# A change to a kernel

A Trainium2 kernel in Tile. Each change is traced through the code before it is run; then its result is given, and at the end why.

## The inputs

From the reference program:

~~~python
kernel_name = 'mk_perceiver_d1_seqx_r2_0d6eca'
~~~

The reference program's inputs, by name, type and shape:

~~~text
x: float32 [1, 256, 512]
ctx_1024: float32 [1, 25088, 512]
L0_xattn_Wq: float32 [512, 512]
L0_xattn_bq: float32 [512]
L0_xattn_Wk: float32 [512, 512]
L0_xattn_bk: float32 [512]
L0_xattn_Wv: float32 [512, 512]
L0_xattn_bv: float32 [512]
L0_attn_w_in: float32 [1536, 512]
L0_attn_kernel_offsets: float32 [16, 16]
L0_attn_kernel_amplitudes: float32 [16, 16]
L0_attn_kernel_sharpness: float32 [16, 16]
L0_ffn_Wg: float32 [512, 8]
L0_ffn_W1: float32 [8, 512, 1024]
L0_ffn_W2: float32 [8, 512, 1024]
L0_ffn_W3: float32 [8, 1024, 512]
~~~

## The kernel

This version passes the check below. Parts that the changes do not touch are left out, as marked.

~~~python
from contextlib import ExitStack
import concourse.bass as bass
import concourse.tile as tile
from concourse import mybir
from concourse._compat import with_exitstack
F32 = mybir.dt.float32
F32R = mybir.dt.float32r
AF = mybir.ActivationFunctionType
ALU = mybir.AluOpType
AX = mybir.AxisListType
PSUM = bass.MemoryType.PSUM
DRAM = bass.MemoryType.DRAM
D = 512
NTOK = 256
NQ = 128
NH = 8
NK = 12544
CB = 512
E = 8
HID = 1024
CAP = 128
NT = E + 1
NM = 256
NREF = 1
SAFE = 2.0**60
NBLK = 29
AH = 16
HD = 32
XSCALE = 0.125
ASCALE = 1.0 / (HD ** 0.5)
EPS = 1e-5
def bias_ap(rep, h, p, p2, more):
    o, base = {0: (1, 127), 1: (0, 128), -1: (0, 127)}[p2 - p]
    row = rep[2 * h + o, 0, :]
    return bass.AP(
        tensor=row.tensor, offset=row.offset + base, ap=[[255, 128], *more, [1, 128]]
    )
def rank_top(nc, pool, lg, tri, mask):
    mine = lg.unsqueeze(2).broadcast_to([128, E, E])
    other = lg.unsqueeze(1).broadcast_to([128, E, E])
    gt = pool.tile([128, E, E], F32, name="ggt", bufs=2)
    nc.vector.tensor_tensor(gt, other, mine, ALU.is_gt)
    eq = pool.tile([128, E, E], F32, name="geq", bufs=2)
    nc.vector.tensor_tensor(eq, other, mine, ALU.is_equal)
    nc.vector.tensor_mul(eq, eq, tri)
    nc.vector.tensor_add(gt, gt, eq)
    rank = pool.tile([128, E], F32, name="grank", bufs=2)
    nc.vector.reduce_sum(rank, gt, axis=AX.X)
    nc.vector.tensor_scalar(mask, rank, 1.5, None, ALU.is_lt)
def combine(nc, pool, lg, mask, comb):
    nm = pool.tile([128, 1], F32, name="gnm", bufs=2)
    nc.vector.tensor_reduce(nm, lg, AX.X, ALU.max, negate=True)
    em = pool.tile([128, E], F32, name="gem", bufs=2)
    nc.scalar.activation(em, lg, AF.Exp, bias=nm)
    nc.vector.tensor_mul(em, em, mask)
    sm = pool.tile([128, 1], F32, name="gsm2", bufs=2)
    nc.vector.reduce_sum(sm, em, axis=AX.X)
    nc.vector.reciprocal(sm, sm)
    nc.vector.tensor_scalar(comb, em, sm, None, ALU.mult)
# ... lines 60 to 67 left out
):
    nc = tc.nc
    out_v = out.rearrange("(i p) c -> i p c", p=2)
    const = ctx.enter_context(tc.tile_pool(name="const", bufs=1))
    fast = ExitStack()
    small = fast.enter_context(tc.tile_pool(name="small", bufs=4))
    dram = ctx.enter_context(tc.tile_pool(name="dram", bufs=2, space=DRAM))
    psp = fast.enter_context(tc.tile_pool(name="psp", bufs=2, space=PSUM))
    aux = {"pool": None, "tag": "av"}
    rawp = fast.enter_context(tc.tile_pool(name="raw", bufs=8))
    blk = fast.enter_context(tc.tile_pool(name="blk", bufs=NBLK))
    def ps_tile(tag, shape=(128, 512)):
        if tag == "pt":
            tag = aux["tag"]
        pool = psp if tag in ("pj", "av") else aux["pool"]
        return pool.tile(list(shape), F32, tag=tag, name=f"ps_{tag}")
    def raw_tile():
        return rawp.tile([128, 512], F32, tag="raw", name="raw")
    def blk_tile(shape=(128, 2, 512), dt=F32R):
        return blk.tile(list(shape), dt, tag="blk", name="blk")
    def r32(ap):
        return ap.bitcast(F32)
    def split(hi, lo, src, eng_hi=None, eng_lo=None):
        (eng_hi or nc.scalar.copy)(hi, src)
        (eng_lo or nc.vector).tensor_sub(lo, src, r32(hi))
    def split_pair(src, eng_hi=None, eng_lo=None):
        t = blk_tile()
        split(t[:, 0, :], t[:, 1, :], src, eng_hi, eng_lo)
        return t[:, 0, :], t[:, 1, :]
    def mm3(ps, lhs, rhs, nk):
        for k in range(nk):
            mm3_step(ps, lhs(k), rhs(k), k == 0, k == nk - 1)
    def mm3_step(ps, lhs, rhs, start, stop):
        (lh, ll), (rh, rl) = lhs, rhs
        for i, (a, b) in enumerate(((lh, rh), (lh, rl), (ll, rh))):
            nc.tensor.matmul(ps, a, b, start=start and i == 0, stop=stop and i == 2)
    tri = const.tile([128, E, E], F32, name="tri")
    lt = const.tile([128, 128], F32, name="lt")
    iota = const.tile([128, CAP], F32, name="iota")
    wg_sb = const.tile([128, 4, E], F32, name="wg_sb")
    ones = const.tile([128, 128], F32, name="ones")
    nc.vector.memset(ones, 1.0)
    bad = const.tile([128, 2], F32, name="bad")
    flag = const.tile([128, 2], mybir.dt.int32, name="flag")
    mhalf = const.tile([128, 1], F32, name="mhalf")
    nc.vector.memset(mhalf, -0.5)
    def layernorm(dst, src):
        st = small.tile([128, nc.vector.BN_STATS_DIM], F32, name="ln_st")
        nc.vector.bn_stats(st, src)
        mv = small.tile([128, nc.vector.BN_AGGR_DIM], F32, name="ln_mv")
        nc.vector.bn_aggr(mv, st)
        ve = small.tile([128, 1], F32, name="ln_ve")
        nc.vector.tensor_scalar(ve, mv[:, 1:2], EPS, None, ALU.add)
        rs = small.tile([128, 1], F32, name="ln_rs")
        nc.gpsimd.tensor_tensor(rs, ve, mhalf, ALU.pow)
        nc.vector.tensor_scalar(dst, src, mv[:, 0:1], rs, ALU.subtract, ALU.mult)
    def turn4(src, tag="pt"):
        pt = ps_tile(tag, (128, 4, 128))
        for c in range(4):
            nc.tensor.transpose(pt[:, c, :], src[:, c * 128 : (c + 1) * 128], ident)
        return pt
    blocks = [(p, t0, min(CB, NK - t0)) for p in range(2) for t0 in range(0, NK, CB)]
    NB = len(blocks)
    xraw = {}
    cx = {}
    def load_chunk(b, c):
        p, t0, n = blocks[b]
        r = raw_tile()
        nc.sync.dma_start(out=r[:, :n], in_=ctxT[p, c * 128 : (c + 1) * 128, t0 : t0 + n])
        xraw[b, c] = r
    def load(b):
        for c in range(4):
            load_chunk(b, c)
    def csplit(b, c, *engs):
        n = blocks[b][2]
        r = xraw.pop((b, c))
        t = blk_tile()
        h, l = t[:, 0, :n], t[:, 1, :n]
        split(h, l, r[:, :n], *engs)
        cx[b, c] = (h, l)
    wraw = {}
    def load_w(nm, src, c):
        wraw[nm, c] = raw_tile()
        nc.sync.dma_start(out=wraw[nm, c], in_=src[c * 128 : (c + 1) * 128, :])
    warm = const.tile([128, 1], F32, name="warm")
# ... lines 153 to 156 left out
    bk_sb = const.tile([128, 4], F32, name="bk_sb")
    nc.sync.dma_start(out=bk_sb, in_=bk)
    x1 = const.tile([128, 2, D], F32, name="x1")
    nc.sync.dma_start(out=x1, in_=x.rearrange("(i p) c -> i p c", p=2))
    ident = const.tile([128, 128], F32, name="ident")
    nc.sync.dma_start(out=ident, in_=ident_d)
    bq_sb = const.tile([128, 4], F32, name="bq_sb")
    nc.sync.dma_start(out=bq_sb, in_=bq)
    ii = const.tile([128, 64], F32, name="ii")
    nc.sync.dma_start(out=ii, in_=ii_d)
    with ExitStack() as xs:
        aux["pool"] = xs.enter_context(tc.tile_pool(name="pss", bufs=1, space=PSUM))
        wp = xs.enter_context(tc.tile_pool(name="xw", bufs=1))
        pp = xs.enter_context(tc.tile_pool(name="pp", bufs=2))
        qd = wp.tile([128, 2, NH, 2, NQ], F32R, name="qd")
# ... lines 172 to 176 left out
        def row_half(g):
            return slice(64 * g, 64 * g + 64)
        def unit_k(b, j):
            n = blocks[b][2]
            s = slice(j * 128, j * 128 + 128)
            ps = ps_tile("pj")
            mm3(ps[:, :n], lambda k: (wk[k][0][:, s], wk[k][1][:, s]), lambda k: cx[b, k], 4)
            return lambda: k_done(ps, b, j)
        def k_done(ps, b, j):
            n = blocks[b][2]
            t = blk_tile()
            for g in range(2):
                r, o = row_half(g), row_half(1 - g)
                bias = bk_sb[r, j : j + 1]
                nc.scalar.activation(t[r, g, :n], ps[r, :n], AF.Identity, bias=bias)
                nc.vector.scalar_tensor_tensor(
                    t[o, g, :n], ps[r, :n], bias, r32(t[r, g, :n]), ALU.add, ALU.subtract
                )
            kt[b, j] = t
        def v_step(ps, b, i, k):
            s = slice(i * 128, i * 128 + 128)
            mm3_step(ps, (cx[b, k][0][:, s], cx[b, k][1][:, s]), wv[k], k == 0, k == 3)
        def v_done(ps, b, i):
            t = blk_tile((128, NH, 2, 64))
            psv = ps.rearrange("t (h d) -> t h d", h=NH)
            split(t[:, :, 0, :], t[:, :, 1, :], psv)
            vt[b, i] = t
        def unit_v(b, i):
            ps = ps_tile("pj")
            for k in range(4):
                v_step(ps, b, i, k)
            return lambda: v_done(ps, b, i)
        def units(b):
            nch = blocks[b][2] // 128
            return [lambda j=j: unit_k(b, j) for j in range(4)] + [
                lambda i=i: unit_v(b, i) for i in range(nch)
            ]
        vps = [ps_tile(t) for t in ("pj", "av", "pj", "av")]
# ... lines 215 to 225 left out
        xn = blk_tile(dt=F32)
        xh = blk_tile((128, 4, NTOK))
        xl = blk_tile((128, 4, NTOK))
# ... lines 229 to 242 left out
            ps = ps_tile("pj", (128, NTOK))
# ... lines 244 to 262 left out
        bias_dram = dram.tile([AH, 2, 256], F32, name="bias_dram", bufs=1)
        bias_rep = dram.tile([AH * 2, 128, 256], F32, name="bias_rep", bufs=1)
        def tisa():
            rel = raw_tile()
            nc.sync.dma_start(out=rel, in_=rel_d.partition_broadcast(128))
            sel = small.tile([128, 2, AH], F32, name="sel", bufs=1)
            nc.sync.dma_start(out=sel, in_=sel_d)
            prm = small.tile([128, 3, 2], F32, name="prm", bufs=1)
            for i, t in enumerate((toff, tamp, tsh)):
                nc.sync.dma_start(
                    out=prm[:, i, :], in_=t.rearrange("(t h) k -> (h k) t", t=2)
                )
            return rel, sel, prm
        def tisa_t(st, t):
            rel, sel, prm = st
            nsh = small.tile([128, 1], F32, name="nsh")
# ... lines 279 to 286 left out
            am = small.tile([128, AH], F32, name="am")
            nc.vector.tensor_scalar(am, sel[:, t, :], prm[:, 1, t : t + 1], None, ALU.mult)
            return am, diff
        def tisa_end(parts):
            psb = ps_tile("av", (AH, 512))
            for t in range(2):
                nc.tensor.matmul(psb, *parts[t], start=(t == 0), stop=(t == 1))
            bsb = raw_tile()[:AH, :]
            nc.vector.tensor_copy(bsb, psb)
            nc.gpsimd.dma_start(out=bias_dram.rearrange("h o m -> h (o m)"), in_=bsb)
            nc.gpsimd.dma_start(
                out=bias_rep,
# ... lines 299 to 305 left out
        def first(b):
            return blocks[b][1] == 0
        def key_max(b):
            p = blocks[b][0]
            mx = small.tile([128, NH], F32, name="mx", bufs=2)
            for j in range(4):
                ps = ps_tile("av", (128, 2, NM))
                k = kt[b, j]
                for g in range(2):
                    for i in range(2):
                        nc.tensor.matmul(
                            ps[:, g, :], qd[:, p, 2 * j + g, i, :], k[:, g, :NM],
                            start=(i == 0), stop=(i == 1),
                        )
                nc.vector.reduce_max(mx[:, 2 * j : 2 * j + 2], ps, axis=AX.X)
            md = dram.tile([NH, NQ], F32, name="md")
            nc.gpsimd.dma_start(out=md.rearrange("h q -> q h"), in_=mx)
            ref[p] = wp.tile([128, NH, NQ], F32, name="ref", bufs=NREF)
            nc.gpsimd.dma_start(out=ref[p], in_=md.partition_broadcast(128))
        def scores(b, j):
# ... lines 326 to 337 left out
            e = pp.tile([128, 4, 2 * NQ], F32, name="e")
# ... lines 339 to 344 left out
        def halves(b, j, e):
            p, t0, n = blocks[b]
            nch = n // 128
            t = pp.tile([128, 4, 2, 2, NQ], F32R, name="ptt")
            ev = e[:, :nch, :].rearrange("t i (h q) -> t i h q", h=2)
            split(t[:, :nch, :, 0, :], t[:, :nch, :, 1, :], ev)
            if first(b) and j == 0:
                lacc[p] = wp.tile([128, NH, NQ], F32, name="lacc")
            l = lacc[p][:, 2 * j : 2 * j + 2, :].rearrange("t h q -> t (h q)")
            u = e[:, 0:2, :]
            if nch == 4:
                u = pp.tile([128, 2, 2 * NQ], F32, name="lsum", bufs=1)
# ... lines 357 to 366 left out
            ps = ps_tile("av", (128, 2, 2 * NQ))
# ... lines 368 to 379 left out
        def add_up(b, j, ps):
            p = blocks[b][0]
            if first(b):
                if j == 0:
                    acc[p] = wp.tile([128, 4, 2, 2 * NQ], F32, name="acc")
                nc.scalar.copy(acc[p][:, j], ps)
            else:
                nc.vector.tensor_add(acc[p][:, j], acc[p][:, j], ps)
        def per_head(ap):
            return ap.unsqueeze(2).broadcast_to([128, NH, 64])
        def heads(ap):
            return ap.rearrange("q (h d) -> q h d", h=NH)
        fin = {}
        def finish_sum(p):
            pl = ps_tile("av", (128, NH))
            for h in range(NH):
                nc.tensor.matmul(
                    pl[:, h : h + 1], lacc[p][:, h, :], ones[:, 0:1], start=True, stop=True
                )
            rl = small.tile([128, NH], F32, name="rl")
            nc.vector.reciprocal(rl, pl)
            fin[p] = rl
            ok = small.tile([128, NH], F32, name="ok")
            nc.vector.tensor_scalar(ok, pl, SAFE, None, ALU.is_le)
            nc.vector.reduce_sum(bad[:, p : p + 1], ok, axis=AX.X)
        def finish(p):
            ps = ps_tile("av")
            for h in range(NH):
                for i in range(2):
                    nc.tensor.matmul(
                        ps[:, h * 64 : h * 64 + 64],
                        acc[p][:, h // 2, h % 2, i * NQ : i * NQ + NQ], ii,
                        start=(i == 0), stop=(i == 1),
                    )
            t = raw_tile()
            nc.vector.tensor_mul(heads(t), heads(ps), per_head(fin.pop(p)))
            nc.vector.tensor_add(x1[:, p, :], x1[:, p, :], t)
        wi = {}
        wi_raw = {}
        sa = {}
        def load_wi(i):
            g, c = divmod(i, 4)
            wi_raw[i] = raw_tile()
            e0 = (0, 2 * D, D)[g]
            nc.sync.dma_start(
                out=wi_raw[i], in_=winT[c * 128 : (c + 1) * 128, e0 : e0 + D]
            )
        def split_wi(i):
            wi[i] = split_pair(wi_raw.pop(i), *((nc.scalar.copy, nc.gpsimd) if i % 2 else ()))
        def pair(g, i):
            return g // 4 * 8 + g % 4 + 4 * i
        def load_bias(i):
            bt = blk_tile((128, 2, 2, 2, 128), F32)
            for p in range(2):
                for p2 in range(2):
                    src = bias_ap(bias_rep, pair(i, 0), p, p2, [[8 * 128 * 256, 2]])
                    nc.sync.dma_start(out=bt[:, :, p, p2, :], in_=src)
            sa["bt", i] = bt
        def sa_norm(p):
            if p == 0:
                sa["xn"] = blk_tile(dt=F32)
            layernorm(sa["xn"][:, p, :], x1[:, p, :])
        def sa_turn(p):
            pt = turn4(sa["xn"][:, p, :])
            t = blk_tile((128, 2, 4, 128))
            split(t[:, 0], t[:, 1], pt)
            sa["x", p] = t
        def sa_proj(p, g):
            t = sa["x", p]
            ps = ps_tile("pj")
            mm3(ps, lambda k: (t[:, 0, k, :], t[:, 1, k, :]), lambda k: wi[4 * g + k], 4)
            if g == 2:
                if p == 0:
                    sa["v"] = blk_tile(dt=F32)
                nc.scalar.copy(sa["v"][:, p, :], ps)
                return
            r = raw_tile()
            if g == 1:
                nc.scalar.mul(r, ps, ASCALE)
            else:
                nc.scalar.copy(r, ps)
            sa["kq", p, g] = r
        def sa_place(p, g):
            pt = turn4(sa.pop(("kq", p, g)))
            s = slice(p * 128, p * 128 + 128)
            h, l = ("kh", "kl") if g == 0 else ("qh", "ql")
            if p == 0:
                sa[h] = blk_tile((128, 4, NTOK))
                sa[l] = blk_tile((128, 4, NTOK))
            split(sa[h][:, :, s], sa[l][:, :, s], pt)
        extra = {}
        def at(b, h, f, *a):
            extra.setdefault((b, h), []).append((f, a))
        def tail_consts():
            nc.sync.dma_start(out=tri, in_=tri_d.partition_broadcast(128))
            nc.sync.dma_start(out=lt, in_=lt_d)
            nc.sync.dma_start(out=iota, in_=iota_d.partition_broadcast(128))
            nc.sync.dma_start(out=wg_sb, in_=wg.rearrange("(c p) e -> p c e", p=128))
# ... lines 478 to 487 left out
        at(NB - 2, 0, sa_norm, 0)
        at(NB - 2, 1, sa_turn, 0)
        for i in range(4):
            at(NB - 2, 0, load_wi, i)
            at(NB - 2, i, split_wi, i)
        for i in range(4, 12):
            at(NB - 2, i // 4, load_wi, i)
            if i < 8:
                at(NB - 1, (i - 4) // 2, split_wi, i)
        for i in range(8):
            at(NB - 1, i // 2, load_bias, i)
        at(NB - 1, 1, sa_proj, 0, 0)
        at(NB - 1, 2, sa_place, 0, 0)
        at(NB - 1, 2, sa_proj, 0, 1)
# ... lines 502 to 530 left out
        add = attend(*pend)
# ... lines 532 to 537 left out
        sa_place(0, 1)
        sa_proj(0, 2)
        sa_turn(1)
        sa_proj(1, 0)
        sa_proj(1, 1)
        sa_place(1, 0)
        sa_place(1, 1)
    with ExitStack() as es:
        aux["pool"] = es.enter_context(tc.tile_pool(name="pst", bufs=2, space=PSUM))
        aux["tag"] = "turn"
        mp = es.enter_context(tc.tile_pool(name="moe", bufs=1))
# ... lines 549 to 559 left out
        def wload(n):
            for t, m, c, g in seq[state["loaded"] : state["loaded"] + n]:
                src = {1: w1, 2: w2, 3: w3}[m]
                cs, gs = slice(c * 128, (c + 1) * 128), slice(g * 512, g * 512 + 512)
                if t < E:
                    src = src[t, cs, gs]
                else:
                    if "top" not in state:
                        state["top"] = nc.values_load(
                            flag[0:1, 1:2], engines=[mybir.EngineType.SP],
                            min_val=0, max_val=E - 1,
                        )
                    src = src[bass.ds(state["top"], 1), cs, gs].rearrange("e p d -> (e p) d")
                r = raw_tile()
                nc.sync.dma_start(out=r, in_=src)
                wrawq.append(r)
            state["loaded"] += n
        def wsplit(n):
            for key in seq[state["split"] : state["split"] + n]:
                i = state["split"]
                wts[key] = split_pair(
                    wrawq.pop(0),
                    nc.vector.tensor_copy if i % 3 == 0 else nc.scalar.copy,
                    nc.gpsimd if i % 2 == 0 else nc.vector,
                )
                state["split"] += 1
                wload(1)
        xf = mp.tile([128, 4, NTOK], F32, name="xf")
        lg = mp.tile([128, 2, E], F32, name="glg")
        mask = mp.tile([128, 2, E], F32, name="mask")
        slot = mp.tile([128, 2, E], F32, name="slot")
        comb = mp.tile([128, 2, E], F32, name="comb")
        sel = mp.tile([128, 2, NT, CAP], F32R, name="gsel")
        selT = mp.tile([128, NT, 2, 128], F32R, name="selT")
        comb2 = mp.tile([128, 2], F32, name="comb2")
        xs = {}
        def route_norm(p):
            if p == 0:
                xs["n"], xs["h"], xs["l"] = blk_tile(dt=F32), blk_tile(), blk_tile()
            layernorm(xs["n"][:, p, :], x1[:, p, :])
        def route_turn(p):
            pt = turn4(xs["n"][:, p, :])
            nc.scalar.copy(xf[:, :, p * 128 : p * 128 + 128], pt)
            split(
                xs["h"][:, p, :], xs["l"][:, p, :], xs["n"][:, p, :],
                nc.vector.tensor_copy, nc.gpsimd,
            )
        def route_rank(p):
            ps = ps_tile("pt", (128, E))
            for c in range(4):
                nc.tensor.matmul(
                    ps, xf[:, c, p * 128 : p * 128 + 128], wg_sb[:, c, :],
                    start=(c == 0), stop=(c == 3),
                )
            nc.vector.tensor_copy(lg[:, p, :], ps)
            rank_top(nc, small, lg[:, p, :], tri, mask[:, p, :])
        def route_slot(p):
            ps = ps_tile("pt", (128, E))
            nc.tensor.matmul(ps, lt, mask[:, p, :], start=True, stop=(p == 0))
            if p == 1:
                nc.tensor.matmul(ps, ones, mask[:, 0, :], start=False, stop=True)
            s = slot[:, p, :]
            nc.vector.scalar_tensor_tensor(s, ps, 1.0, mask[:, p, :], ALU.add, ALU.mult)
            nc.vector.tensor_scalar(s, s, -1.0, None, ALU.add)
        def route_sel(p, tiles):
            for t in tiles:
                nc.vector.tensor_scalar(
                    sel[:, p, t, :], iota, slot[:, p, t : t + 1], None, ALU.is_equal
                )
        def route_comb(p):
            combine(nc, small, lg[:, p, :], mask[:, p, :], comb[:, p, :])
        def route_top():
            ps = ps_tile("pt", (128, E))
            for p in range(2):
                nc.tensor.matmul(ps, ones, mask[:, p, :], start=(p == 0), stop=(p == 1))
            cnt = small.tile([128, E], F32, name="cnt", bufs=1)
            nc.vector.tensor_scalar(cnt, ps, float(E), None, ALU.mult)
            nc.vector.tensor_sub(cnt, cnt, iota[:, :E])
            top = small.tile([128, E], F32, name="top", bufs=1)
            cmax = small.tile([128, 1], F32, name="cmax", bufs=2)
            nc.vector.reduce_max(cmax, cnt, axis=AX.X)
            nc.vector.tensor_scalar(top, cnt, cmax, None, ALU.is_equal)
            topf = small.tile([128, E], F32, name="topf", bufs=1)
            nc.vector.tensor_mul(topf, top, iota[:, :E])
            cmax = small.tile([128, 1], F32, name="cmax", bufs=2)
# ... lines 645 to 647 left out
            tmp = small.tile([128, 2, E], F32, name="gtmp", bufs=1)
            slot2 = small.tile([128, 2], F32, name="slot2", bufs=1)
# ... lines 650 to 658 left out
            over = small.tile([128, 2, E], F32, name="over", bufs=1)
# ... lines 660 to 662 left out
            big = small.tile([128, 1], F32, name="gbig", bufs=1)
            nc.vector.tensor_reduce(big, over, AX.XY, ALU.add)
            out_of = small.tile([128, 1], F32, name="gout", bufs=1)
            nc.vector.reduce_sum(out_of, bad, axis=AX.X)
            nc.vector.tensor_sub(big, big, out_of)
            nc.vector.tensor_scalar(big, big, 2.0 * NH, None, ALU.add)
            tot = ps_tile("pt", (128, 1))
            nc.tensor.matmul(tot, ones, big, start=True, stop=True)
            nc.vector.tensor_copy(flag[:, 0:1], tot)
        with tc.tile_pool(name="sal", bufs=4) as lp:
            lsm = [small.tile([128, AH], F32, name="alsum", bufs=2) for p in range(2)]
            nmx = [small.tile([128, AH], F32, name="anm", bufs=2) for p in range(2)]
            po = {}
            def logits(i):
                p, g = divmod(i, AH // 2)
                ps = ps_tile("s" if i % 2 else "pj", (128, 2, NTOK))
                for j in range(2):
                    h = pair(g, j)
                    r = slice(32 * (h % 4), 32 * (h % 4) + 32)
                    qs = slice(p * 128, p * 128 + 128)
                    q = [sa[n][r, h // 4, qs] for n in ("qh", "ql")]
                    k = [sa[n][r, h // 4, :] for n in ("kh", "kl")]
                    mm3_step(ps[:, j, :], q, k, True, True)
                lt_ = lp.tile([128, 2, NTOK], F32, name="lg")
                for j in range(2):
                    h = pair(g, j)
                    nc.vector.tensor_tensor_reduce(
                        out=lt_[:, j, :], in0=ps[:, j, :],
                        in1=sa["bt", g][:, j, p, :, :].rearrange("q a m -> q (a m)"),
                        scale=-1.0, scalar=3.0e38, op0=ALU.add, op1=ALU.min,
                        accum_out=nmx[p][:, h : h + 1],
                    )
                    nc.scalar.activation(
                        lt_[:, j, :], lt_[:, j, :], AF.Exp, bias=nmx[p][:, h : h + 1],
                        scale=-1.0, accum_out=lsm[p][:, h : h + 1],
                    )
                return lt_
            def weigh(i, lt_):
                pt = turn4(lt_.rearrange("q i m -> q (i m)"))
                t = lp.tile([128, 2, 2, 128], F32, name="aprT", bufs=3)
                cp = nc.scalar.copy if i % 2 else nc.vector.tensor_copy
                cp(t.rearrange("m i a q -> m (i a) q"), pt)
                return t
            def values(i, t):
                p, g = divmod(i, AH // 2)
                if g == 0:
                    po[p] = ps_tile("av")
                for j in range(2):
                    hs = slice(pair(g, j) * HD, (pair(g, j) + 1) * HD)
                    for a in range(2):
                        nc.tensor.matmul(
                            po[p][:, hs], t[:, j, a, :], sa["v"][:, a, hs],
                            start=(a == 0), stop=(a == 1),
                        )
            def sa_done(p):
                rl = small.tile([128, AH], F32, name="arl", bufs=2)
                nc.vector.reciprocal(rl, lsm[p])
                t = lp.tile([128, AH, HD], F32, name="afin", bufs=1)
                nc.vector.tensor_mul(
                    t, po[p].rearrange("q (h d) -> q h d", h=AH),
                    rl.unsqueeze(2).broadcast_to([128, AH, HD]),
                )
                nc.vector.tensor_add(
                    x1[:, p, :], x1[:, p, :], t.rearrange("q h d -> q (h d)")
                )
            NI = AH
            steps = {
                8: [lambda: sa_done(0)],
                9: [lambda: route_norm(0)],
                10: [lambda: route_turn(0)],
                11: [lambda: route_rank(0)],
                12: [lambda: route_slot(0), lambda: route_comb(0)],
                13: [lambda: route_sel(0, range(4))],
                14: [lambda: route_sel(0, range(4, E))],
            }
            wload(8)
            lgs = {i: logits(i) for i in range(3)}
            sa_proj(1, 2)
            ts = {}
            for i in range(NI):
                ts[i] = weigh(i, lgs.pop(i))
                if i + 3 < NI:
                    lgs[i + 3] = logits(i + 3)
                if i > 0:
                    values(i - 1, ts.pop(i - 1))
                wsplit(1 if i < 13 else 0)
                for f in steps.get(i, ()):
                    f()
            values(NI - 1, ts.pop(NI - 1))
            with tc.high_priority(300):
                sa_done(1)
        sa.clear()
        xp = es.enter_context(tc.tile_pool(name="xg", bufs=2))
        hp = es.enter_context(tc.tile_pool(name="hp", bufs=2))
        with tc.high_priority(300):
            route_norm(1)
            route_turn(1)
            route_rank(1)
            route_slot(1)
            route_sel(1, range(3))
        xg = {}
        def gather(g, tags):
            hi = xp.tile([128, 4, 3 * CAP], F32R, name="xgh")
            lo = xp.tile([128, 4, 3 * CAP], F32R, name="xgl")
            xg[g] = hi, lo
            def step(c, i, tag):
                ps = ps_tile(tag, (128, 3 * CAP))
                for p in range(2):
                    nc.tensor.matmul(
                        ps,
                        xs["hl"[i]][:, p, c * 128 : (c + 1) * 128],
                        sel[:, p, 3 * g : 3 * g + 3, :].rearrange("t e s -> t (e s)"),
                        start=(p == 0), stop=(p == 1),
                    )
                (nc.vector.tensor_copy if i else nc.scalar.copy)(xg[g][i][:, c, :], ps)
            return [
                lambda c=c, i=i: step(c, i, tags[(2 * c + i) % len(tags)])
                for c in range(4) for i in range(2)
            ]
        def scatter_prep(t):
            ps = ps_tile("pt", (128, 2, 128))
            for p in range(2):
                nc.tensor.transpose(ps[:, p, :], r32(sel[:, p, t, :]), ident)
            nc.scalar.copy(selT[:, t, :, :], ps)
        hs = {}
        def up(t, g, mid):
            xh, xl = xg[t // 3]
            s = slice((t % 3) * CAP, (t % 3 + 1) * CAP)
            pss = []
            for n, tg in ((1, "pj"), (2, "s")):
                ps = ps_tile(tg)
                mm3(ps, lambda k: (xh[:, k, s], xl[:, k, s]), lambda k: wts.pop((t, n, k, g)), 4)
                pss.append(ps)
                if n == 1:
                    for f in mid:
                        f()
            sl = hp.tile([128, 512], F32, name="sl")
            nc.scalar.activation(sl, pss[0], AF.Silu)
            nc.vector.tensor_mul(sl, sl, pss[1])
            hs[t, g] = sl
        def turn(t, g):
            pt = turn4(hs.pop((t, g)))
            hb = blk_tile((128, 2, 4, CAP))
            split(hb[:, 0], hb[:, 1], pt)
            hs[t, g, "t"] = hb
        def down(t, mid):
            ps = ps_tile("av")
# ... lines 810 to 820 left out
        def scatter(t):
            y = hs.pop((t, "y"))
            for p in range(2):
                ps = ps_tile("av")
                for i in range(2):
                    nc.tensor.matmul(
                        ps, selT[:, t, p, :], y[:, i, :], start=(i == 0), stop=(i == 1)
                    )
                w = comb[:, p, t : t + 1] if t < E else comb2[:, p : p + 1]
                nc.vector.scalar_tensor_tensor(
                    x1[:, p, :], ps, w, x1[:, p, :], ALU.mult, ALU.add
                )
        for f in gather(0, ("pt", "av", "s", "pj")):
            f()
        route_comb(1)
        route_sel(1, range(3, E))
        more = []
        for t in range(NT):
            up(t, 0, [lambda: turn(t - 1, 1)] if t > 0 else [route_top])
# ... lines 840 to 857 left out
    n_bad = nc.values_load(flag[0:1, 0:1], min_val=0, max_val=128 * (2 * NH + 2 * E))
    with tc.If(n_bad > 0):
        general_path(
            tc, x, ctxT, wqT, wkT, wvT, bq_sb, bk_sb, bv, winT, wg_sb, w1, w2, w3,
# ... lines 862 to 866 left out
):
    nc = tc.nc
    with ExitStack() as st:
        wp = st.enter_context(tc.tile_pool(name="gw", bufs=1))
        tp = st.enter_context(tc.tile_pool(name="gt", bufs=2))
        psp = st.enter_context(tc.tile_pool(name="gps", bufs=2, space=PSUM))
        def ps_tile(tag, shape):
            return psp.tile(list(shape), F32, tag=tag, name=f"g_{tag}")
        def load_w(tag, src, nk):
            t = wp.tile([128, nk, src.shape[-1]], F32, tag=tag, name=f"g{tag}")
            nc.sync.dma_start(out=t, in_=src.rearrange("(c p) e -> p c e", p=128))
            return t
        def mm(ps, lhs, rhs, nk):
            for k in range(nk):
                nc.tensor.matmul(ps, lhs(k), rhs(k), start=(k == 0), stop=(k == nk - 1))
        mhalf = wp.tile([128, 1], F32, name="gmhalf")
        nc.vector.memset(mhalf, -0.5)
        xn = wp.tile([128, 2, D], F32, name="gxn")
        xT = wp.tile([128, 4, NTOK], F32, name="gxT")
        def norm_turn():
            for p in range(2):
                bs = tp.tile([128, nc.vector.BN_STATS_DIM], F32, name="gbs")
                nc.vector.bn_stats(bs, x1[:, p, :])
                mv = tp.tile([128, nc.vector.BN_AGGR_DIM], F32, name="gmv")
                nc.vector.bn_aggr(mv, bs)
                rs = tp.tile([128, 2], F32, name="grs")
# ... lines 893 to 903 left out
        bv_sb = wp.tile([128, D], F32, name="gbv")
# ... lines 905 to 907 left out
        qT = wp.tile([128, 4, NTOK], F32, name="gq")
# ... lines 909 to 913 left out
        m = wp.tile([128, NH], F32, name="gm")
        l = wp.tile([128, NH], F32, name="gl")
        o = wp.tile([128, NH, 64], F32, name="go")
        for p in range(2):
# ... lines 918 to 920 left out
            with tc.For_i(0, NK // NM, 1) as blk:
                cx = tp.tile([128, 4, NM], F32, name="gcx")
# ... lines 923 to 926 left out
                kT = tp.tile([128, 4, NM], F32, name="gk")
# ... lines 928 to 932 left out
                v = tp.tile([128, 2, D], F32, name="gv")
# ... lines 934 to 937 left out
                for h in range(NH):
# ... lines 939 to 945 left out
                    t = tp.tile([128, 4], F32, name="gsm")
# ... lines 947 to 953 left out
                    e = tp.tile([128, NM], F32, name="ge")
# ... lines 955 to 963 left out
                    eT = tp.tile([128, 2, NQ], F32, name="geT")
# ... lines 965 to 974 left out
        wi = [load_w(t, winT[:, i * D : (i + 1) * D], 4) for i, t in enumerate("abc")]
        kT = wp.tile([128, 4, NTOK], F32, name="gk2")
# ... lines 977 to 982 left out
        v = wp.tile([128, 2, D], F32, name="gv2")
# ... lines 984 to 987 left out
        for p in range(2):
            for h in range(AH):
                bt = tp.tile([128, 2, 128], F32, name="gbt")
                for p2 in range(2):
                    nc.sync.dma_start(out=bt[:, p2, :], in_=bias_ap(bias_rep, h, p, p2, []))
                r = slice(32 * (h % 4), 32 * (h % 4) + 32)
                ps = ps_tile("s", (128, NTOK))
                nc.tensor.matmul(
# ... lines 996 to 998 left out
                e = tp.tile([128, NTOK], F32, name="ge")
                nc.vector.tensor_add(e, ps, bt.rearrange("q a m -> q (a m)"))
                t = tp.tile([128, 4], F32, name="gsm")
# ... lines 1002 to 1007 left out
                eT = tp.tile([128, 2, 128], F32, name="geT")
# ... lines 1009 to 1016 left out
        comb = wp.tile([128, 2, E], F32, name="gcomb")
        for p in range(2):
            ps = ps_tile("s", (128, E))
            mm(ps, lambda k: xT[:, k, p * 128 : p * 128 + 128], lambda k: wg_sb[:, k, :], 4)
            lg = tp.tile([128, E], F32, name="glg")
            nc.vector.tensor_copy(lg, ps)
            mask = tp.tile([128, E], F32, name="gmask")
            rank_top(nc, tp, lg, tri, mask)
            combine(nc, tp, lg, mask, comb[:, p, :])
        for e in range(E):
            a1, a2, a3 = load_w("a", w1[e], 4), load_w("b", w2[e], 4), load_w("c", w3[e], 8)
            hT = tp.tile([128, 8, NTOK], F32, name="ghT", bufs=1)
# ... lines 1029 to 1042 left out
def _layouts(inputs):
# ... lines 1044 to 1048 left out
    for o in range(2):
        r[o] = 255 - 2 * np.arange(256) - o
    sel = np.zeros((128, 2, AH), np.float32)
    for t in range(2):
        for i in range(128):
# ... lines 1054 to 1082 left out
def kernel(**inputs):
# ... lines 1084 to 1088 left out
    for name, a in _layouts(inputs).items():
        arrays[f"in_{name}"] = a
        args.append(
            nc.dram_tensor(f"in_{name}", a.shape, mybir.dt.from_np(a.dtype), kind="ExternalInput").ap()
        )
    out = nc.dram_tensor("out_0", (NTOK, D), F32, kind="ExternalOutput").ap()
# ... lines 1095 to 1099 left out
~~~

## The check

Each version is built for the chip and then run in the instruction-level simulator with its race detector on. The run must end, and the outputs must be finite and agree with the reference within bounds. A version can fail by a data race, a semaphore race, a deadlock, NaN or inf, wrong values, a read of memory that it has not written, or a refusal by the build. The simulator fills memory that was never written with NaN and refuses most reads of bytes that still belong to an earlier tile. Tile gives a tile its slot at its first write; tiles of one tag take their slots in the order in which the code first writes them, while other ready work may be reordered; a deadlock over slots is found when the kernel is built.

## Change 1, to the kernel above

~~~diff
--- before.py
+++ after.py
@@ -29,12 +29,11 @@
 XSCALE = 0.125
 ASCALE = 1.0 / (HD ** 0.5)
 EPS = 1e-5
-def bias_ap(rep, h, p, p2, more):
-    o, base = {0: (1, 127), 1: (0, 128), -1: (0, 127)}[p2 - p]
+def bias_ap(rep, h, p, p2, by_query, more):
+    o, base = {0: (1, 127), 1: (0, 128), -1: (0, 127)}[p - p2]
     row = rep[2 * h + o, 0, :]
-    return bass.AP(
-        tensor=row.tensor, offset=row.offset + base, ap=[[255, 128], *more, [1, 128]]
-    )
+    part, free = ([1, 128], [255, 128]) if by_query else ([255, 128], [1, 128])
+    return bass.AP(tensor=row.tensor, offset=row.offset + base, ap=[part, *more, free])
 def rank_top(nc, pool, lg, tri, mask):
     mine = lg.unsqueeze(2).broadcast_to([128, E, E])
     other = lg.unsqueeze(1).broadcast_to([128, E, E])
@@ -107,7 +106,7 @@
     wg_sb = const.tile([128, 4, E], F32, name="wg_sb")
     ones = const.tile([128, 128], F32, name="ones")
     nc.vector.memset(ones, 1.0)
-    bad = const.tile([128, 2], F32, name="bad")
+    bad = const.tile([128, 4], F32, name="bad")
     flag = const.tile([128, 2], mybir.dt.int32, name="flag")
     mhalf = const.tile([128, 1], F32, name="mhalf")
     nc.vector.memset(mhalf, -0.5)
@@ -292,7 +291,9 @@
             for t in range(2):
                 nc.tensor.matmul(psb, *parts[t], start=(t == 0), stop=(t == 1))
             bsb = raw_tile()[:AH, :]
-            nc.vector.tensor_copy(bsb, psb)
+            bm = small.tile([AH, 1], F32, name="bm", bufs=1)
+            nc.vector.reduce_max(bm, psb, axis=AX.X)
+            nc.vector.tensor_scalar(bsb, psb, bm, None, ALU.subtract)
             nc.gpsimd.dma_start(out=bias_dram.rearrange("h o m -> h (o m)"), in_=bsb)
             nc.gpsimd.dma_start(
                 out=bias_rep,
@@ -425,48 +426,49 @@
                 out=wi_raw[i], in_=winT[c * 128 : (c + 1) * 128, e0 : e0 + D]
             )
         def split_wi(i):
-            wi[i] = split_pair(wi_raw.pop(i), *((nc.scalar.copy, nc.gpsimd) if i % 2 else ()))
-        def pair(g, i):
-            return g // 4 * 8 + g % 4 + 4 * i
+            wi[i] = split_pair(wi_raw.pop(i), nc.scalar.copy, nc.gpsimd)
         def load_bias(i):
             bt = blk_tile((128, 2, 2, 2, 128), F32)
-            for p in range(2):
-                for p2 in range(2):
-                    src = bias_ap(bias_rep, pair(i, 0), p, p2, [[8 * 128 * 256, 2]])
-                    nc.sync.dma_start(out=bt[:, :, p, p2, :], in_=src)
+            for p2 in range(2):
+                for p in range(2):
+                    src = bias_ap(bias_rep, 2 * i, p, p2, False, [[2 * 128 * 256, 2]])
+                    nc.sync.dma_start(out=bt[:, :, p2, p, :], in_=src)
             sa["bt", i] = bt
         def sa_norm(p):
             if p == 0:
                 sa["xn"] = blk_tile(dt=F32)
             layernorm(sa["xn"][:, p, :], x1[:, p, :])
         def sa_turn(p):
-            pt = turn4(sa["xn"][:, p, :])
-            t = blk_tile((128, 2, 4, 128))
-            split(t[:, 0], t[:, 1], pt)
-            sa["x", p] = t
-        def sa_proj(p, g):
-            t = sa["x", p]
+            if p == 0:
+                sa["xh"] = blk_tile((128, 4, NTOK))
+                sa["xl"] = blk_tile((128, 4, NTOK))
+            s = slice(p * 128, p * 128 + 128)
+            split(sa["xh"][:, :, s], sa["xl"][:, :, s], turn4(sa["xn"][:, p, :]))
+        def sa_v(p):
+            s = slice(p * 128, p * 128 + 128)
             ps = ps_tile("pj")
-            mm3(ps, lambda k: (t[:, 0, k, :], t[:, 1, k, :]), lambda k: wi[4 * g + k], 4)
-            if g == 2:
-                if p == 0:
-                    sa["v"] = blk_tile(dt=F32)
-                nc.scalar.copy(sa["v"][:, p, :], ps)
-                return
-            r = raw_tile()
-            if g == 1:
-                nc.scalar.mul(r, ps, ASCALE)
-            else:
-                nc.scalar.copy(r, ps)
-            sa["kq", p, g] = r
-        def sa_place(p, g):
-            pt = turn4(sa.pop(("kq", p, g)))
-            s = slice(p * 128, p * 128 + 128)
-            h, l = ("kh", "kl") if g == 0 else ("qh", "ql")
-            if p == 0:
-                sa[h] = blk_tile((128, 4, NTOK))
-                sa[l] = blk_tile((128, 4, NTOK))
-            split(sa[h][:, :, s], sa[l][:, :, s], pt)
+            mm3(ps, lambda k: (sa["xh"][:, k, s], sa["xl"][:, k, s]), lambda k: wi[8 + k], 4)
+            nc.scalar.copy(sa["v", p][:, :, :HD], ps.rearrange("t (h d) -> t h d", h=AH))
+        def sa_ones():
+            for p in range(2):
+                sa["v", p] = blk_tile((128, AH, 2 * HD), F32)
+                nc.gpsimd.memset(sa["v", p][:, :, HD:], 1.0)
+        def sa_kq(j, g):
+            if j == 0:
+                sa[g, 0] = blk_tile((128, 4, NTOK))
+                sa[g, 1] = blk_tile((128, 4, NTOK))
+            s = slice(j * 128, j * 128 + 128)
+            ps = ps_tile("pj", (128, NTOK))
+            mm3(
+                ps,
+                lambda k: (wi[4 * g + k][0][:, s], wi[4 * g + k][1][:, s]),
+                lambda k: (sa["xh"][:, k, :], sa["xl"][:, k, :]),
+                4,
+            )
+            hi, lo = sa[g, 0][:, j, :], sa[g, 1][:, j, :]
+            f = ASCALE if g else 1.0
+            nc.scalar.mul(hi, ps, f)
+            nc.vector.scalar_tensor_tensor(lo, ps, f, r32(hi), ALU.mult, ALU.subtract)
         extra = {}
         def at(b, h, f, *a):
             extra.setdefault((b, h), []).append((f, a))
@@ -487,18 +489,13 @@
         at(half, 0, finish, 0)
         at(NB - 2, 0, sa_norm, 0)
         at(NB - 2, 1, sa_turn, 0)
-        for i in range(4):
-            at(NB - 2, 0, load_wi, i)
-            at(NB - 2, i, split_wi, i)
-        for i in range(4, 12):
-            at(NB - 2, i // 4, load_wi, i)
-            if i < 8:
-                at(NB - 1, (i - 4) // 2, split_wi, i)
+        for i in range(12):
+            at(NB - 2 + i // 8, i % 8 // 2, load_wi, i)
+        for i in range(8):
+            at(NB - 2 + (i + 2) // 8, (i + 2) % 8 // 2, split_wi, i)
         for i in range(8):
             at(NB - 1, i // 2, load_bias, i)
-        at(NB - 1, 1, sa_proj, 0, 0)
-        at(NB - 1, 2, sa_place, 0, 0)
-        at(NB - 1, 2, sa_proj, 0, 1)
+        at(NB - 1, 3, sa_ones)
         key_max(0)
         pend = None
         evac = []
@@ -535,13 +532,10 @@
         for i in range(8, 12):
             split_wi(i)
         sa_norm(1)
-        sa_place(0, 1)
-        sa_proj(0, 2)
         sa_turn(1)
-        sa_proj(1, 0)
-        sa_proj(1, 1)
-        sa_place(1, 0)
-        sa_place(1, 1)
+        sa_v(0)
+        for g in range(2):
+            sa_kq(0, g)
     with ExitStack() as es:
         aux["pool"] = es.enter_context(tc.tile_pool(name="pst", bufs=2, space=PSUM))
         aux["tag"] = "turn"
@@ -665,101 +659,85 @@
             out_of = small.tile([128, 1], F32, name="gout", bufs=1)
             nc.vector.reduce_sum(out_of, bad, axis=AX.X)
             nc.vector.tensor_sub(big, big, out_of)
-            nc.vector.tensor_scalar(big, big, 2.0 * NH, None, ALU.add)
+            nc.vector.tensor_scalar(big, big, 2.0 * (NH + AH), None, ALU.add)
             tot = ps_tile("pt", (128, 1))
             nc.tensor.matmul(tot, ones, big, start=True, stop=True)
             nc.vector.tensor_copy(flag[:, 0:1], tot)
         with tc.tile_pool(name="sal", bufs=4) as lp:
-            lsm = [small.tile([128, AH], F32, name="alsum", bufs=2) for p in range(2)]
-            nmx = [small.tile([128, AH], F32, name="anm", bufs=2) for p in range(2)]
             po = {}
-            def logits(i):
-                p, g = divmod(i, AH // 2)
-                ps = ps_tile("s" if i % 2 else "pj", (128, 2, NTOK))
-                for j in range(2):
-                    h = pair(g, j)
-                    r = slice(32 * (h % 4), 32 * (h % 4) + 32)
-                    qs = slice(p * 128, p * 128 + 128)
-                    q = [sa[n][r, h // 4, qs] for n in ("qh", "ql")]
-                    k = [sa[n][r, h // 4, :] for n in ("kh", "kl")]
-                    mm3_step(ps[:, j, :], q, k, True, True)
-                lt_ = lp.tile([128, 2, NTOK], F32, name="lg")
-                for j in range(2):
-                    h = pair(g, j)
-                    nc.vector.tensor_tensor_reduce(
-                        out=lt_[:, j, :], in0=ps[:, j, :],
-                        in1=sa["bt", g][:, j, p, :, :].rearrange("q a m -> q (a m)"),
-                        scale=-1.0, scalar=3.0e38, op0=ALU.add, op1=ALU.min,
-                        accum_out=nmx[p][:, h : h + 1],
-                    )
-                    nc.scalar.activation(
-                        lt_[:, j, :], lt_[:, j, :], AF.Exp, bias=nmx[p][:, h : h + 1],
-                        scale=-1.0, accum_out=lsm[p][:, h : h + 1],
-                    )
-                return lt_
-            def weigh(i, lt_):
-                pt = turn4(lt_.rearrange("q i m -> q (i m)"))
-                t = lp.tile([128, 2, 2, 128], F32, name="aprT", bufs=3)
-                cp = nc.scalar.copy if i % 2 else nc.vector.tensor_copy
-                cp(t.rearrange("m i a q -> m (i a) q"), pt)
-                return t
-            def values(i, t):
-                p, g = divmod(i, AH // 2)
-                if g == 0:
-                    po[p] = ps_tile("av")
-                for j in range(2):
-                    hs = slice(pair(g, j) * HD, (pair(g, j) + 1) * HD)
-                    for a in range(2):
+            def logits(h):
+                r, j = slice(32 * (h % 4), 32 * (h % 4) + 32), h // 4
+                ps = ps_tile("s", (128, 2, NTOK))
+                for c in range(2):
+                    k = [sa[0, i][r, j, c * 128 : c * 128 + 128] for i in range(2)]
+                    q = [sa[1, i][r, j, :] for i in range(2)]
+                    mm3_step(ps[:, c, :], k, q, True, True)
+                e = lp.tile([128, 2, NTOK], F32, name="lg")
+                bt = sa["bt", h // 2][:, h % 2].rearrange("m c a q -> m c (a q)")
+                nc.vector.tensor_add(e, ps, bt)
+                nc.scalar.activation(e, e, AF.Exp)
+                return e
+            def values(h, e):
+                if h % 8 == 0:
+                    for p in range(2):
+                        po[p] = ps_tile("av" if h else "turn", (128, 8, 2 * HD))
+                for p in range(2):
+                    for c in range(2):
                         nc.tensor.matmul(
-                            po[p][:, hs], t[:, j, a, :], sa["v"][:, a, hs],
-                            start=(a == 0), stop=(a == 1),
+                            po[p][:, h % 8, :], e[:, c, p * 128 : p * 128 + 128],
+                            sa["v", c][:, h, :], start=(c == 0), stop=(c == 1),
                         )
-            def sa_done(p):
-                rl = small.tile([128, AH], F32, name="arl", bufs=2)
-                nc.vector.reciprocal(rl, lsm[p])
-                t = lp.tile([128, AH, HD], F32, name="afin", bufs=1)
+            def sa_done(p, g):
+                l = po[p][:, :, HD]
+                rl = small.tile([128, 8], F32, name="arl", bufs=2)
+                nc.vector.reciprocal(rl, l)
+                t = lp.tile([128, 8, HD], F32, name="afin", bufs=2)
                 nc.vector.tensor_mul(
-                    t, po[p].rearrange("q (h d) -> q h d", h=AH),
-                    rl.unsqueeze(2).broadcast_to([128, AH, HD]),
-                )
-                nc.vector.tensor_add(
-                    x1[:, p, :], x1[:, p, :], t.rearrange("q h d -> q (h d)")
-                )
-            NI = AH
-            steps = {
-                8: [lambda: sa_done(0)],
-                9: [lambda: route_norm(0)],
-                10: [lambda: route_turn(0)],
-                11: [lambda: route_rank(0)],
-                12: [lambda: route_slot(0), lambda: route_comb(0)],
-                13: [lambda: route_sel(0, range(4))],
-                14: [lambda: route_sel(0, range(4, E))],
-            }
+                    t, po[p][:, :, :HD], rl.unsqueeze(2).broadcast_to([128, 8, HD])
+                )
+                xs_ = x1[:, p, 256 * g : 256 * g + 256]
+                nc.vector.tensor_add(xs_, xs_, t.rearrange("q h d -> q (h d)"))
+                ok = small.tile([128, 8], F32, name="aok", bufs=2)
+                nc.vector.tensor_scalar(ok, l, SAFE, None, ALU.is_le)
+                nc.vector.scalar_tensor_tensor(ok, l, 1.0 / SAFE, ok, ALU.is_ge, ALU.mult)
+                nc.vector.reduce_sum(okc[:, 2 * p + g : 2 * p + g + 1], ok, axis=AX.X)
+            okc = small.tile([128, 4], F32, name="okc", bufs=1)
             wload(8)
-            lgs = {i: logits(i) for i in range(3)}
-            sa_proj(1, 2)
-            ts = {}
-            for i in range(NI):
-                ts[i] = weigh(i, lgs.pop(i))
-                if i + 3 < NI:
-                    lgs[i + 3] = logits(i + 3)
-                if i > 0:
-                    values(i - 1, ts.pop(i - 1))
-                wsplit(1 if i < 13 else 0)
-                for f in steps.get(i, ()):
-                    f()
-            values(NI - 1, ts.pop(NI - 1))
+            es_ = {}
+            for h in range(AH):
+                es_[h] = logits(h)
+                if h == 0:
+                    sa_v(1)
+                if h % 4 == 1 and h < 12:
+                    for g in range(2):
+                        sa_kq(h // 4 + 1, g)
+                if h == 10:
+                    for p in range(2):
+                        sa_done(p, 0)
+                if h > 1:
+                    values(h - 2, es_.pop(h - 2))
+                if h < 13:
+                    wsplit(1)
+            values(AH - 2, es_.pop(AH - 2))
+            values(AH - 1, es_.pop(AH - 1))
             with tc.high_priority(300):
-                sa_done(1)
+                for p in range(2):
+                    sa_done(p, 1)
+            nc.vector.tensor_add(bad[:, 2:4], okc[:, 0:2], okc[:, 2:4])
         sa.clear()
         xp = es.enter_context(tc.tile_pool(name="xg", bufs=2))
         hp = es.enter_context(tc.tile_pool(name="hp", bufs=2))
         with tc.high_priority(300):
-            route_norm(1)
-            route_turn(1)
-            route_rank(1)
-            route_slot(1)
-            route_sel(1, range(3))
+            for p in range(2):
+                route_norm(p)
+            for p in range(2):
+                route_turn(p)
+            for p in range(2):
+                route_rank(p)
+            for p in range(2):
+                route_slot(p)
+            for p in range(2):
+                route_sel(p, range(3))
         xg = {}
         def gather(g, tags):
             hi = xp.tile([128, 4, 3 * CAP], F32R, name="xgh")
@@ -832,8 +810,10 @@
                 )
         for f in gather(0, ("pt", "av", "s", "pj")):
             f()
-        route_comb(1)
-        route_sel(1, range(3, E))
+        for p in range(2):
+            route_comb(p)
+        for p in range(2):
+            route_sel(p, range(3, E))
         more = []
         for t in range(NT):
             up(t, 0, [lambda: turn(t - 1, 1)] if t > 0 else [route_top])
@@ -855,7 +835,7 @@
         scatter(NT - 1)
         nc.sync.dma_start(out=out_v, in_=x1)
     fast.close()
-    n_bad = nc.values_load(flag[0:1, 0:1], min_val=0, max_val=128 * (2 * NH + 2 * E))
+    n_bad = nc.values_load(flag[0:1, 0:1], min_val=0, max_val=128 * (2 * NH + 2 * AH + 2 * E))
     with tc.If(n_bad > 0):
         general_path(
             tc, x, ctxT, wqT, wkT, wvT, bq_sb, bk_sb, bv, winT, wg_sb, w1, w2, w3,
@@ -989,7 +969,9 @@
             for h in range(AH):
                 bt = tp.tile([128, 2, 128], F32, name="gbt")
                 for p2 in range(2):
-                    nc.sync.dma_start(out=bt[:, p2, :], in_=bias_ap(bias_rep, h, p, p2, []))
+                    nc.sync.dma_start(
+                        out=bt[:, p2, :], in_=bias_ap(bias_rep, h, p, p2, True, [])
+                    )
                 r = slice(32 * (h % 4), 32 * (h % 4) + 32)
                 ps = ps_tile("s", (128, NTOK))
                 nc.tensor.matmul(
@@ -1047,7 +1029,7 @@
     rel = np.arange(512).reshape(2, 256)
     r = np.empty((2, 256), np.float32)
     for o in range(2):
-        r[o] = 255 - 2 * np.arange(256) - o
+        r[o] = 2 * np.arange(256) + o - 255
     sel = np.zeros((128, 2, AH), np.float32)
     for t in range(2):
         for i in range(128):
~~~

### Trace

**Step 1. The hunks.**
- `bias_ap`: key `p - p2`, new `by_query` swaps the partition and free steps.
- `bad` grows to [128, 4].
- `tisa_end`: `bm` [16, 1], row maximum subtracted from `psb`.
- `split_wi` always uses ScalarE and GpSimd; `load_bias` takes heads 2i, 2i+1; `sa_turn` fills `xh`, `xl`; new `sa_v`, `sa_ones`, `sa_kq` (tags blk, pj).
- `at` schedule: `load_wi`, `split_wi`, `sa_ones` move (tags raw, blk).
- Tail of the first phase: `sa_v(0)`, `sa_kq(0, g)`.
- Constant `2.0 * (NH + AH)`.
- Attention: transposed logits in tag s, `po` in tags turn then av, `sa_done(p, g)`, `okc`, `bad[:, 2:4]`.
- Routing of both p runs after attention; `max_val` grows.
- General path uses `by_query=True`; `_layouts` negates `r`.

**Step 2. Does the bias table still give the same values?** Token index is 2i+p. Old: address = base + m − q (mod 256), since step 255 over identical rows of 256. For p2 = p: o=1, r = 255 − 2(127+m−q) − 1 = 2(q−m), so query position minus key position. New, partition m, free q, p = p2: r = 2(127+q−m) + 1 − 255 = 2(q−m). For p−p2 = 1: o=0, base 128: 2(128+q−m) − 255 = 2(q−m)+1. For −1: base 127: 2(q−m)−1. All three equal (2q+p) − (2m+p2). Largest offset is 128 + 255·127 + 127 = 32640 < 32768. Head stride `2 * 128 * 256` is two rows of `bias_rep`, one head; `bt[:, h % 2]` is (c=p2, a=p, q). The values match. The middle of `tisa_t` is left out.

**Step 3. General path.** `ap=[[1,128],[255,128]]`: address base + q + 255m, same value by symmetry. The last dim is strided, so one descriptor per element: 16384 over 16 engines, 1024 each, far under 65,535. The Trainium skill, "DMA: Bandwidth & Descriptors", describes this as a slow lowering, and its build-time refusals concern transpose, cast and accumulate. Whether the builder accepts it is not decided by the printed lines.

**Step 4. Exp without a row maximum.** `nc.scalar.activation(e, e, AF.Exp)` acts on scaled q·k plus a bias ≤ 0. The per-head constant `bm` cancels in the ratio. Inputs are layer-normed, and overflow needs logits near 88; the input scale is not printed. `l` is column `HD` of `po`, from the ones half of `sa["v", c]`. `bm` is read on 16 partitions from partition 0, and `psb` is the single PSUM input. Legal.

**Step 5. Who writes `sa["v", p]`?** `sa_ones` memsets `[:, :, HD:]` in SBUF on GpSimd; `sa_v` writes `[:, :, :HD]`. Size 16·64·4 = 4096 bytes, equal to the blk slot. `sa_v(1)` is at h=0, first read in `values(0)` at h=2. `sa_kq(1, g)` at h=1, (2) at h=5, (3) at h=9; readers `logits(4)`, `logits(8)`, `logits(12)` come later. `sa_v(0)` reads `wi[8..11]`, split in the printed context just above. Every read has its writer.

**Step 6. PSUM slots and groups.** Tags pj, av, s, turn at two slots each: 8 banks, each new tile 2048 bytes. `po` for heads 0 to 7 takes both turn slots at h=2; nothing else uses turn until `route_turn`. At h=10 `sa_done(p, 0)` runs after `values(7)` (h=9) and before `values(8)` rebinds `po` to av. In `values`, each (p, h) group runs c=0 then c=1 back to back; the next head's start clears bits, not data, as the Trainium skill, "PSUM — Partial Sum Buffer", states. In `logits` both groups use the same row slice `r`, so one row tile per bank. Tag lg: `e` of h is freed at h+2, three live of four.

**Step 7. The flag.** `bad[:, 0:2]` sums to 16 and `bad[:, 2:4]` to the four `okc` columns, 4·8 = 32. The constant is 2(8+16) = 48, so the count cancels. All four `okc` columns are written before the add.

**Step 8. Raw slots (8).** Block 48 (NB = 50, NB−2): loads i = 0,1 at h0, 2,3 at h1, 4,5 at h2, 6,7 at h3. Splits: (i+2): i = 0,1 at h1, 2,3 at h2, 4,5 at h3, 6,7 at block 49 h0. Loads are registered before splits, so at h1 four wi raws are live, at h2 four, at h3 four, at block 49 h0 four (6..9), h1 four (8..11). The old schedule held at h1 loads 0..7 less one split, seven or more, so the peak falls. The context-chunk loads sit in the left-out loop.

**Step 9. Blk slots (`NBLK = 29`).** Does the live set at block 49 fit? New, by h=3 of block 49: xn 1, xh and xl 2, wi 0..7 8, bt 8, v 2 = 21, none freed before the tail. Old at the same point: xn 1, x0 1, wi 8, bt 8, kh and kl 2 = 20; `wi[0..3]` also stay for `sa_proj(1, 0)`. Block 49 has n = 12544 − 24·512 = 256, so kt 4 and vt 2; its cx are dead by then. That gives 21 + 6 = 27 at most. In block 48: cx of block 49 (4), kt and vt of block 48 (8), kt and vt of 49 growing (6), kt freeing per j. At h1 new adds xn, xh, xl, wi 0,1 = 5 against old xn, x0, wi 0,1 = 4; at h3 new 3 + 6 = 9, old 2 + 4 = 6; 9 + 18 = 27 as an upper bound, with vt of block 47 gone after the pending `attend`. At block 49 h0: 3 + 8 + 2 bt = 13, plus vt48 4 and six of block 49 = 23.

**Step 10. Blk slots in the tail.** After the loop: 21, plus `split_wi(8..11)` = 25, with kt and vt freed by the last `attend` (partly left out, needs no blk shown). `sa_kq(0, g)` adds 4: 29, exactly the pool. xn frees after `sa_turn(1)`, giving 28. `wi[8..11]` free after `sa_v(1)` at h=0, written before `wsplit(1)` at h=0, which takes slot 29 or a freed one: 24+1. Then each h adds one weight tile, none consumed until `up`. Frees: bt every second h, wi 0..7, xh and xl (10) after h=9. Count after h=8: 24 + 9 − 4 (bt 0..3) = 29; in h=8, the ninth split needs the slot of bt3, freed by `logits(7)`, earlier in order. At h=9: `logits(9)` frees bt4, `sa_kq(3, g)` frees ten, needing no new blk. After h=12: 29 − 11 − 1 + 4 = 21. The peak equals 29 and every wait rests on earlier instructions. Other long-lived blk tiles (`wk`, `wv` from left-out lines) die with block 49's units, before this phase; if they are eight blk tiles, step 9 rises.

**Step 11. Weighing step 10's correction.** `wk[k][0]`, `wk[k][1]` have the pair form that `split_pair` returns, and `wp` shows no such tile, so eight blk tiles are likely. At block 48 the cx and `wv` free only after the matmuls of block 49's last unit; `wk` frees after its last K unit. With six units over four h, the last ends at h3; new holds 7 at h2 against old 5. The loop that fixes the order is left out, so a slot deadlock is possible and not shown.

**Step 12. Forecast.** Values, writers, PSUM groups and the flag close. Open risks, by when met: a blk deadlock at build in block 48 (possible, undetermined by printed lines), a refusal of the strided DMA, then overflow or tolerance. The riskiest printed access is the ninth `wsplit(1)` at 29 slots, closed by `nc.vector.tensor_add(e, ps, bt)` of `logits(7)` freeing bt3. A pass is forecast, with deadlock the chief alternative.

Verdict before the run: it passes the check (chance of passing: 57 in 100).

### Result

The version passed the check.

## Why change 1 passed

A near version read memory that it had not written, or went out of bounds:

~~~text
RuntimeError: Attempt to read data for psum tensor ps_av_14625 (id: 841) accessed memory that's potentially conflicting with
  - ps_av_14194 (line 82, id: 816)
~~~

From that version to this one:

~~~diff
--- before.py
+++ after.py
@@ -712,9 +712,9 @@
                     for g in range(2):
                         sa_kq(h // 4 + 1, g)
-                if h > 1:
-                    values(h - 2, es_.pop(h - 2))
                 if h == 10:
                     for p in range(2):
                         sa_done(p, 0)
+                if h > 1:
+                    values(h - 2, es_.pop(h - 2))
                 if h < 13:
                     wsplit(1)
~~~

The tightest place is `po`, a dict keyed by `p` alone. `values` rebinds it when `h % 8 == 0`: `po[p] = ps_tile("av" if h else "turn", (128, 8, 2 * HD))`. `sa_done(p, 0)` must read the turn tiles of heads 0 to 7 after `values(7)` (h=9) and before `values(8)` (h=10). The `if h == 10:` block standing above `values(h - 2, es_.pop(h - 2))` gives exactly that order.

The near version calls `values(8)` first. `po[p]` then names a new av tile in which only `[:, 0, :]` is written, 64 of 512 columns. `sa_done` reads `po[p][:, :, HD]` over all 8 heads, and 7 of them lie in bytes still owned by an earlier av tile. The message fits: a read of `ps_av_14625` conflicts with `ps_av_14194`. It names no instruction; the reader is likely `nc.vector.reciprocal(rl, l)`.

The rule comes from the code: the name `po[p]` is resolved when `sa_done` is traced, so written order picks the tile. The refusal of bytes belonging to an earlier tile is the simulator's. On a chip the near version would add head 8's result into `x1` columns 0 to 31 and values made from stale PSUM into columns 32 to 255, and drop heads 0 to 7 (not run).

The kernel before the change needed no such order between halves: `po[0]` and `po[1]` were each bound once.

The trace in hindsight. Step 6 decided it: `sa_done(p, 0)` runs "before `values(8)` rebinds `po` to av". Step 12 ranked the ninth `wsplit(1)` riskiest instead.

Step 6, "each new tile 2048 bytes", is false: the pj tile of `sa_kq` is 256·4 = 1024 bytes. Step 8, "less one split, seven or more", is false: `split_wi(1)` was registered before loads 4 to 7, so six were live at h1. Step 10's "29, exactly the pool" at `sa_kq(0, g)` still counts xn, whose last reader `sa_turn(1)` is written above `sa_kq(0, g)`: in written order that point holds 28, and 29 is first reached at h=8.

Steps 9 to 11 rested on the left-out loop and a guess about `wk`, `wv`; step 4 on an unprinted input scale. The result settles that no blk deadlock occurs, that the build accepts the strided `by_query` DMA, and that outputs are finite and within bounds. It does not show which path produced them.

To carry over. When a change reuses one name or dict key for successive PSUM tiles in a skewed loop, run the trip on which the key is rebound and check that the last reader of the old tile is written above the rebinding call.
